# A change to a kernel

A Trainium2 kernel in Tile for eight cores. Each change is traced through the code before it is run; then its result is given, and at the end why.

## The inputs

From the reference program:

~~~python
kernel_name = 'mk_flamingo_gated_d1_seqx_r4_92af99'
~~~

The reference program's inputs, by name, type and shape, before any split over the cores:

~~~text
x: bfloat16 [4, 512, 512]
ctx_2048: bfloat16 [4, 512, 512]
g_xattn: bfloat16 [1]
g_ffn: bfloat16 [1]
L0_xattn_Wq: bfloat16 [512, 512]
L0_xattn_bq: bfloat16 [512]
L0_xattn_Wk: bfloat16 [512, 512]
L0_xattn_bk: bfloat16 [512]
L0_xattn_Wv: bfloat16 [512, 512]
L0_xattn_bv: bfloat16 [512]
L0_xattn_Wo: bfloat16 [512, 512]
L0_xattn_bo: bfloat16 [512]
L0_ffn_weight: bfloat16 [512, 512]
L0_ffn_scale_weight: bfloat16 [512]
L0_ffn_bias: bfloat16 [512]
~~~

## The kernel

This version passes the check below.

~~~python
import concourse.bass as bass
import concourse.tile as tile
from concourse import mybir
from concourse.replica_groups import get_cc_xor_peer_info
BF = mybir.dt.bfloat16
F32 = mybir.dt.float32
ALU = mybir.AluOpType
ACTF = mybir.ActivationFunctionType
AX = mybir.AxisListType
GROUP = [list(range(8))]
ALL8 = ("core_a", "core_b", "hbm")
def input_shard_spec():
    return {
        "x": (("core_a", "core_b"), "hbm", None),
        "ctx_2048": (("core_a", "core_b"), "hbm", None),
        "L0_xattn_Wq": (ALL8, None),
        "L0_xattn_Wk": (ALL8, None),
        "L0_xattn_Wv": (ALL8, None),
        "L0_xattn_Wo": (ALL8, None),
        "L0_ffn_weight": (ALL8, None),
        "L0_ffn_scale_weight": (ALL8,),
    }
def kernel(tc, ins, outs):
    nc = tc.nc
    ET = mybir.EngineType
    out = outs[0]
    with (
        tc.sbuf_pool(name="const", bufs=1) as cst,
        tc.sbuf_pool(name="work", bufs=2) as wk,
        tc.psum_pool(name="ptr", bufs=2) as ptr,
        tc.psum_pool(name="pmm", bufs=4) as pmm,
        tc.psum_pool(name="pres", bufs=2) as pres,
    ):
        x_flat = ins["x"][:, :, :].flatten_outer_dims().rearrange("(t p) d -> p t d", p=128)
        c_flat = ins["ctx_2048"][:, :, :].flatten_outer_dims().rearrange("(t p) d -> p t d", p=128)
        ctx = cst.tile([128, 2, 512], BF, name="ctx")
        xs = cst.tile([128, 2, 512], BF, name="xs")
        wkeys = {"k": "L0_xattn_Wk", "q": "L0_xattn_Wq", "v": "L0_xattn_Wv", "o": "L0_xattn_Wo", "f": "L0_ffn_weight"}
        wn = {k: cst.tile([128, 256], BF, name="wn_" + k) for k in wkeys}
        gg = cst.tile([128, 2], BF, name="gg")
        scr = cst.tile([128, 1], BF, name="scr")
        bias = cst.tile([128, 512], BF, name="bias")
        bias2 = cst.tile([128, 512], BF, name="bias2")
        wT = {k: cst.tile([128, 8, 256], BF, name="wT_" + k) for k in wkeys}
        recv = [cst.tile([128, 8, w], BF, name="recv%d" % i) for i, w in enumerate((512, 256, 256))]
        shared = [wT[k][:] for k in wkeys] + [r[:] for r in recv]
        with tc.collective(replica_groups=GROUP, shared_outs=shared, sems=10) as cc, tc.manual_schedule():
            def load_w(k):
                nc.sync.dma_start(out=wn[k][:], in_=ins[wkeys[k]][:, :].rearrange("o (h f) -> h o f", h=2))
            load_w("k")
            load_w("q")
            nc.sync.dma_start(out=ctx[:], in_=c_flat)
            nc.sync.dma_start(out=xs[:], in_=x_flat)
            load_w("v")
            load_w("o")
            load_w("f")
            nc.sync.dma_start(out=scr[:], in_=ins["L0_ffn_scale_weight"][:].unsqueeze(0).unsqueeze(2)
                              .broadcast_to([2, 64, 1]))
            ident = cst.tile([128, 128], BF, name="ident")
            mL = cst.tile([128, 4, 2, 16], BF, name="mL")
            mR = cst.tile([128, 16, 2, 16], BF, name="mR")
            epsv = cst.tile([128, 1], F32, name="epsv")
            negid = cst.tile([128, 128], BF, name="negid")
            blk1 = cst.tile([128, 128], BF, name="blk1")
            nc.vector.memset(ident[:], 0.0)
            nc.vector.memset(mR[:], 0.0)
            nc.vector.memset(bias[:], 0.0)
            nc.vector.memset(mL[:], 0.0)
            nc.vector.memset(epsv[:], 1e-5)
            nc.vector.memset(blk1[:], 0.0)
            for r in range(4):
                nc.vector.memset(blk1[32 * r:32 * r + 32, 32 * r:32 * r + 32], 1.0)
            nc.gpsimd.affine_select(out=ident[:], in_=ident[:], compare_op=ALU.not_equal, fill=1.0,
                                    base=0, pattern=[[-1, 128]], channel_multiplier=1)
            nc.vector.memset(bias2[:], 0.0)
            for i, k in enumerate("kqv"):
                nc.gpsimd.dma_start(out=bias[i:i + 1, :], in_=ins["L0_xattn_b" + k][:].unsqueeze(0))
            nc.sync.dma_start(out=bias2[0:1, :], in_=ins["L0_xattn_bo"][:].unsqueeze(0))
            nc.sync.dma_start(out=bias2[1:2, :], in_=ins["L0_ffn_bias"][:].unsqueeze(0))
            nc.vector.tensor_scalar(negid[:], ident[:], -1.0, None, op0=ALU.mult)
            tg = cst.tile([128, 2], F32, name="tg")
            gsel = cst.tile([128, 2], BF, name="gsel")
            scf = cst.tile([128, 1], F32, name="scf")
            def evac(eng, o, i):
                if eng == "a":
                    nc.scalar.copy(o, i)
                else:
                    nc.vector.tensor_copy(o, i)
            incs = []
            def share(k, sem, src, eng, paired):
                ps = ptr.tile([128, 4, 64], BF, name="tr", tag="tr")
                for c in range(2):
                    nc.tensor.transpose(ps[:, 2 * c:2 * c + 2, :].rearrange("p h o -> p (h o)"),
                                        src[:, c * 128:(c + 1) * 128], ident[:])
                ws = cst.tile([128, 4, 64], BF, name="ws_" + k)
                if paired:
                    evac(eng, ws[:].rearrange("p c (d e) -> p c d e", e=2), ps[:].rearrange("p c (e d) -> p c d e", e=2))
                else:
                    evac(eng, ws[:], ps[:])
                n = cc.remote_dma_broadcast_einops(wT[k][:], ws[:].rearrange("p c o -> p (c o)"),
                                                   remote_sem=sem, repeat="R p f -> S p R f")
                incs.append((sem, n, k))
            def wap(k, c):
                return wT[k][:].rearrange("p r (c o) -> p r c o", c=4)[:, :, (c % 2) * 2 + c // 2, :]
            def transpose_act(src, eng, name):
                dst = wk.tile([128, 4, 128], BF, name=name, tag=name)
                ps = ptr.tile([128, 4, 128], BF, name="tr", tag="tr")
                for c in range(4):
                    nc.tensor.transpose(ps[:, c, :], src[:, c * 128:(c + 1) * 128], ident[:])
                evac(eng, dst[:], ps[:])
                return dst
            def stats(src):
                st = wk.tile([128, 6], F32, name="st", tag="st")
                nc.vector.bn_stats(st[:], src)
                return moments(st[:])
            def moments(st):
                mv = wk.tile([128, 2], F32, name="mv", tag="mv")
                lv = wk.tile([128, 1], F32, name="lv", tag="lv")
                rs = wk.tile([128, 1], F32, name="rs", tag="rs")
                nc.vector.bn_aggr(mv[:], st)
                nc.scalar.activation(lv[:], mv[:, 1:2], ACTF.Ln, bias=epsv[:])
                nc.scalar.activation(rs[:], lv[:], ACTF.Exp, scale=-0.5)
                return mv, rs
            def project(actT, k, bi, name, eng="a"):
                ps = pmm.tile([128, 512], F32, name="mm", tag="mm")
                mms = [lambda c=c: nc.tensor.matmul(ps[:], actT[:, c, :], wap(k, c), start=c == 0, stop=False,
                                                    skip_group_check=True) for c in range(4)]
                mms.append(lambda: nc.tensor.matmul(
                    ps[:], ident[:, bi:bi + 1].broadcast_to([128, 128]),
                    bias[:].rearrange("p (a e d) -> p a d e", e=2, d=32), start=False, stop=True,
                    skip_group_check=True))
                def copy_out():
                    nat = wk.tile([128, 512], BF, name=name, tag=name)
                    evac(eng, nat[:], ps[:])
                    return nat
                return mms, copy_out
            def run(mms):
                for f in mms:
                    f()
            def to_heads(nat, name):
                o = wk.tile([128, 32, 16], BF, name=name, tag=name)
                nc.vector.transpose(o[:].rearrange("p t h -> p (t h)").bitcast(F32).rearrange("p (t a) -> p a t", a=8),
                                    nat[:].bitcast(F32).rearrange("p (a d) -> p a d", d=32))
                return o
            def v_pairs(vt):
                v2 = wk.tile([128, 16, 32], BF, name="v2", tag="v2")
                nc.vector.transpose(v2[:], vt[:].rearrange("p (a t) h -> p a (t h)", t=2))
                return v2
            def mask():
                s = pmm.tile([128, 16, 32], F32, name="mm", tag="mm")
                nc.tensor.matmul(s[:].rearrange("p a c -> p (a c)"), mL[:].rearrange("p r t h -> p (r t h)"),
                                 mR[:].rearrange("p a t g -> p (a t g)"), start=True, stop=True, skip_group_check=True)
                return s
            def quads(body):
                for p in range(16):
                    for r in range(4):
                        body(p, slice(32 * r, 32 * r + 32))
            def scores(s, qT, kT):
                q = qT[:].rearrange("p t h -> p (t h)")
                k = kT[:].rearrange("p t h -> p (t h)")
                quads(lambda p, rr: nc.tensor.matmul(s[rr, p, :], q[rr, 32 * p:32 * p + 32], k[rr, 32 * p:32 * p + 32],
                                                     start=False, stop=True, skip_group_check=True))
            def rowmax(s):
                mx = wk.tile([128, 16], BF, name="mx", tag="mx")
                nc.vector.tensor_reduce(mx[:], s[:], axis=AX.X, op=ALU.max)
                return mx
            def expo(s, mx):
                nc.tensor.matmul(s[:], negid[:], mx[:].unsqueeze(2).broadcast_to([128, 16, 32]), start=False,
                                 stop=True, skip_group_check=True)
                pr = wk.tile([128, 8, 32, 2], BF, name="pr", tag="pr")
                nc.scalar.activation(pr[:].rearrange("p a c e -> p a e c"),
                                     s[:].rearrange("p (a e) c -> p a e c", e=2), ACTF.Exp)
                return pr
            def p_transpose(pr):
                pT = wk.tile([128, 8, 32, 2], BF, name="pT", tag="pT")
                nc.vector.transpose(pT[:].rearrange("p a c e -> p (a c e)").bitcast(F32),
                                    pr[:].rearrange("p a c e -> p (a c e)").bitcast(F32))
                return pT
            def log_sums(pT):
                sm = pmm.tile([128, 512], F32, name="mm", tag="mm")
                nc.tensor.matmul(sm[:], blk1[:], pT[:].rearrange("p a c e -> p (a c e)"), start=True, stop=True)
                ls = wk.tile([128, 512], F32, name="ls", tag="ls")
                nc.scalar.activation(ls[:], sm[:], ACTF.Ln)
                return ls
            def inv(ls):
                rc = wk.tile([128, 8, 2, 32], F32, name="rc", tag="rc")
                nc.scalar.activation(rc[:].rearrange("p a e c -> p a c e"),
                                     ls[:].rearrange("p (a c e) -> p a c e", a=8, e=2), ACTF.Exp, scale=-1.0)
                return rc
            def pv_mm(vP, pT):
                pv = pmm.tile([128, 512], F32, name="mm", tag="mm")
                quads(lambda p, rr: nc.tensor.matmul(pv[rr, 32 * p:32 * p + 32], vP[rr, p, :], pT[rr, p // 2, :, p % 2],
                                                     start=True, stop=True, skip_group_check=True))
                return pv
            def attn_nat(pv, rc):
                o = wk.tile([128, 8, 32, 2], BF, name="o", tag="o")
                nc.vector.tensor_mul(o[:].rearrange("p a t e -> p t a e"),
                                     pv[:].rearrange("p (t a e) -> p t a e", a=8, e=2),
                                     rc[:].rearrange("p x y c -> p (x y c)").rearrange("p (t a e) -> p t a e", a=8, e=2))
                an = wk.tile([128, 512], BF, name="an", tag="an")
                nc.vector.transpose(an[:].bitcast(F32), o[:].rearrange("p a t e -> p (a t e)").bitcast(F32))
                return an
            res = [pres.tile([128, 512], F32, name="res", tag="res") for _ in range(2)]
            def warm(n):
                for _ in range(n):
                    nc.tensor.matmul(res[1][:], ident[:], mR[:].rearrange("p a t g -> p (a t g)"),
                                     start=True, stop=True, skip_group_check=True)
            nc.scalar.preload_act_table_set("natural_log_exp_and_others")
            warm(1)
            share("k", cc.sems[0], wn["k"], "v", True)
            share("q", cc.sems[1], wn["q"], "a", True)
            nc.gpsimd.dma_start(out=gg[:, 0:1], in_=ins["g_xattn"][:].unsqueeze(0).broadcast_to([128, 1]))
            nc.gpsimd.dma_start(out=gg[:, 1:2], in_=ins["g_ffn"][:].unsqueeze(0).broadcast_to([128, 1]))
            warm(2)
            cT = [transpose_act(ctx[:, t, :], "va"[t], "cT") for t in range(2)]
            share("v", cc.sems[2], wn["v"], "a", True)
            nc.gpsimd.affine_select(out=mL[:], in_=mL[:], compare_op=ALU.not_equal, fill=1.0,
                                    base=0, pattern=[[0, 4], [-1, 2], [0, 16]], channel_multiplier=1)
            nc.gpsimd.affine_select(out=mR[:], in_=mR[:], compare_op=ALU.not_equal, fill=-1e30,
                                    base=-1, pattern=[[0, 16], [1, 2], [0, 16]], channel_multiplier=1)
            xn = []
            st = [stats(xs[:, t, :]) for t in range(2)]
            for t in range(2):
                mv, rs = st[t]
                n = wk.tile([128, 512], BF, name="xn", tag="xn")
                nc.vector.tensor_scalar(n[:], xs[:, t, :], mv[:, 0:1], rs[:], op0=ALU.subtract, op1=ALU.mult)
                xn.append(n)
            def skip(ps, t, lo, hi):
                nc.tensor.matmul(ps, ident[:], xs[:, t, lo:hi], start=True, stop=False, skip_group_check=True)
            skip(res[0][:], 0, 0, 512)
            skip(res[1][:, 0:256], 1, 0, 256)
            for i, k in enumerate("kqv"):
                cc.wait_inc(incs[i][0], incs[i][1], acquire=[wT[k][:]])
            mk0, ck0 = project(cT[0], "k", 0, "kn")
            run(mk0)
            kn0 = ck0()
            xT0 = transpose_act(xn[0], "a", "xT")
            xT1 = transpose_act(xn[1], "v", "xT")
            mq0, cq0 = project(xT0, "q", 1, "qn")
            run(mq0)
            kT0 = to_heads(kn0, "kT")
            qn0 = cq0()
            mv0, cv0 = project(cT[0], "v", 2, "vn")
            run(mv0)
            qT0 = to_heads(qn0, "qT")
            s0 = mask()
            scores(s0, qT0, kT0)
            vn0 = cv0()
            mk1, ck1 = project(cT[1], "k", 0, "kn")
            run(mk1[:3])
            mx0 = rowmax(s0)
            pr0 = expo(s0, mx0)
            run(mk1[3:])
            vt0 = to_heads(vn0, "vt")
            vP0 = v_pairs(vt0)
            kn1 = ck1()
            mq1, cq1 = project(xT1, "q", 1, "qn")
            run(mq1[:3])
            pT0 = p_transpose(pr0)
            ls0 = log_sums(pT0)
            pv0 = pv_mm(vP0, pT0)
            run(mq1[3:])
            gm = cst.tile([128, 2], F32, name="gm")
            nc.vector.tensor_scalar(gm[:], gg[:], 40.0, None, op0=ALU.min)
            nc.scalar.activation(gm[:], gm[:], ACTF.Exp, scale=2.0)
            kT1 = to_heads(kn1, "kT")
            nc.vector.tensor_scalar(gm[:], gm[:], 1.0, None, op0=ALU.add)
            nc.vector.reciprocal(gm[:], gm[:])
            nc.vector.tensor_scalar(tg[:], gm[:], -2.0, 1.0, op0=ALU.mult, op1=ALU.add)
            rc0 = inv(ls0)
            qn1 = cq1()
            nc.vector.tensor_mul(scf[:], scr[:], tg[:, 1:2])
            nc.vector.tensor_mul(gsel[:], ident[:, 0:2], tg[:])
            wos = cst.tile([128, 256], BF, name="wos")
            wfs = cst.tile([128, 256], BF, name="wfs")
            nc.vector.tensor_scalar(wos[:].rearrange("p (a d e) -> p a d e", d=32, e=2),
                                    wn["o"][:].rearrange("p (a e d) -> p a d e", d=32, e=2), tg[:, 0:1], None,
                                    op0=ALU.mult)
            nc.vector.tensor_scalar(wfs[:], wn["f"][:], scf[:], None, op0=ALU.mult)
            share("o", cc.sems[3], wos, "v", False)
            share("f", cc.sems[3], wfs, "v", False)
            cc.wait_inc(cc.sems[3], incs[3][1] + incs[4][1], acquire=[wT["o"][:], wT["f"][:]])
            an0 = attn_nat(pv0, rc0)
            qT1 = to_heads(qn1, "qT")
            mv1, cv1 = project(cT[1], "v", 2, "vn")
            run(mv1)
            s1 = mask()
            scores(s1, qT1, kT1)
            aT0 = transpose_act(an0, "a", "aT")
            vn1 = cv1()
            mx1 = rowmax(s1)
            pr1 = expo(s1, mx1)
            vt1 = to_heads(vn1, "vt")
            pT1 = p_transpose(pr1)
            vP1 = v_pairs(vt1)
            def add_rows(ps, lo, hi, actT, k):
                i = "of".index(k)
                nc.tensor.matmul(ps, gsel[:, i:i + 1].broadcast_to([128, 128]), bias2[:, lo:hi],
                                 start=False, stop=False, skip_group_check=True)
                for c in range(4):
                    nc.tensor.matmul(ps, actT[:, c, :], wap(k, c)[:, lo // 64:hi // 64, :],
                                     start=False, stop=c == 3, skip_group_check=True)
            add_rows(res[0][:], 0, 512, aT0, "o")
            ls1 = log_sums(pT1)
            pv1 = pv_mm(vP1, pT1)
            def ln2(parts):
                st = wk.tile([128, len(parts), 6], F32, name="st2", tag="st2")
                for i, (ps, lo, hi) in enumerate(parts):
                    nc.vector.bn_stats(st[:, i, :], ps)
                mv, rs = moments(st[:])
                def normalise():
                    xn2 = wk.tile([128, 512], BF, name="xn2", tag="xn2")
                    for ps, lo, hi in parts:
                        nc.vector.tensor_scalar(xn2[:, lo:hi], ps, mv[:, 0:1], rs[:], op0=ALU.subtract, op1=ALU.mult)
                    return xn2
                return normalise
            norm0 = ln2([(res[0][:], 0, 512)])
            rc1 = inv(ls1)
            x20 = norm0()
            an1 = attn_nat(pv1, rc1)
            x2T0 = transpose_act(x20, "a", "x2T")
            aT1 = transpose_act(an1, "a", "aT")
            add_rows(res[0][:], 0, 512, x2T0, "f")
            nc.scalar.copy(recv[0][:, 0, :], res[0][:])
            resb = pmm.tile([128, 512], F32, name="mm", tag="mm")
            skip(resb[:, 0:256], 1, 256, 512)
            parts = [(res[1][:, 0:256], 0, 256), (resb[:, 0:256], 256, 512)]
            for ps, lo, hi in parts:
                add_rows(ps, lo, hi, aT1, "o")
            ov = out[:, :, :].flatten_outer_dims().rearrange("(r t p) f -> t p r f", r=8, t=2)
            def send(t, buf, cols, near, far):
                for arm in tc.SwitchCoreId([ET.Pool, ET.SP]):
                    rank = arm.logical % 8
                    if rank:
                        peer = get_cc_xor_peer_info(arm.logical, rank, node_id_4=arm.node_id_4)
                        cc.remote_dma(buf[:, rank, :], buf[:, 0, :], remote_sem=near if rank < 4 else far,
                                      pid=peer.peer_pid, routing_id=peer.peer_routing_id,
                                      dma_engine_mask=peer.peer_dma_mask)
                    else:
                        for sem, lo, hi in ((near, 1, 4), (far, 4, 8)):
                            total = 0
                            for r in range(lo, hi):
                                peer = get_cc_xor_peer_info(arm.logical + r, r, node_id_4=arm.node_id_4)
                                total += bin(peer.peer_dma_mask).count("1")
                            cc.wait_inc(sem, total, acquire=[buf[:, lo:hi, :]])
                        for lo, hi in ((0, 4), (4, 8)):
                            nc.sync.dma_start(out=ov[t][:, lo:hi, slice(*cols)], in_=buf[:, lo:hi, :])
            send(0, recv[0], (0, 512), cc.sems[4], cc.sems[5])
            x21 = ln2(parts)()
            x2T1 = transpose_act(x21, "a", "x2T")
            add_rows(*parts[0], x2T1, "f")
            nc.scalar.copy(recv[1][:, 0, :], parts[0][0])
            add_rows(*parts[1], x2T1, "f")
            nc.vector.tensor_copy(recv[2][:, 0, :], parts[1][0])
            send(1, recv[1], (0, 256), cc.sems[6], cc.sems[7])
            send(1, recv[2], (256, 512), cc.sems[8], cc.sems[9])
~~~

## The check

Each version is built for the chip and then run in the instruction-level simulator with its race detector on. The run must end, and the outputs must be finite and agree with the reference within bounds. A version can fail by a data race, a semaphore race, a deadlock, NaN or inf, wrong values, a read of memory that it has not written, or a refusal by the build. The simulator fills memory that was never written with NaN and refuses most reads of bytes that still belong to an earlier tile. Tile gives a tile its slot at its first write; tiles of one tag take their slots in the order in which the code first writes them, while other ready work may be reordered; a deadlock over slots is found when the kernel is built. The race detector takes semaphore waits and drains, with what follows from them, as order. Queue order serves between TensorE's matmuls and transposes, except in the row-tile case below; on another engine it does not order a compute instruction's write after an earlier compute instruction's read, whatever the distance. It also counts as data races, when nothing orders them, two engines on one PSUM bank and 32-partition quadrant, reads included; two matmuls from different row tiles of one tiling mode into one bank and quadrant; and two Pool instructions in which different Q7 cores both read or both write the same 16 partitions, the cores being counted from each operand's start partition. A wait on an engine's compute instruction covers its earlier compute instructions. Most reads of SBUF or PSUM bytes last written under another tensor's name are refused, padding included.

## Change 1, to the kernel above

~~~diff
--- before.py
+++ after.py
@@ -39,12 +39,12 @@
         wn = {k: cst.tile([128, 256], BF, name="wn_" + k) for k in wkeys}
         gg = cst.tile([128, 2], BF, name="gg")
         scr = cst.tile([128, 1], BF, name="scr")
-        bias = cst.tile([128, 512], BF, name="bias")
+        bias = [cst.tile([128, 512], BF, name="bkqv%d" % i) for i in range(3)]
         bias2 = cst.tile([128, 512], BF, name="bias2")
         wT = {k: cst.tile([128, 8, 256], BF, name="wT_" + k) for k in wkeys}
         recv = [cst.tile([128, 8, w], BF, name="recv%d" % i) for i, w in enumerate((512, 256, 256))]
         shared = [wT[k][:] for k in wkeys] + [r[:] for r in recv]
-        with tc.collective(replica_groups=GROUP, shared_outs=shared, sems=10) as cc, tc.manual_schedule():
+        with tc.collective(replica_groups=GROUP, shared_outs=shared, sems=11) as cc, tc.manual_schedule():
             def load_w(k):
                 nc.sync.dma_start(out=wn[k][:], in_=ins[wkeys[k]][:, :].rearrange("o (h f) -> h o f", h=2))
             load_w("k")
@@ -64,7 +64,8 @@
             blk1 = cst.tile([128, 128], BF, name="blk1")
             nc.vector.memset(ident[:], 0.0)
             nc.vector.memset(mR[:], 0.0)
-            nc.vector.memset(bias[:], 0.0)
+            for b in bias:
+                nc.vector.memset(b[:], 0.0)
             nc.vector.memset(mL[:], 0.0)
             nc.vector.memset(epsv[:], 1e-5)
             nc.vector.memset(blk1[:], 0.0)
@@ -74,10 +75,14 @@
                                     base=0, pattern=[[-1, 128]], channel_multiplier=1)
             nc.vector.memset(bias2[:], 0.0)
             for i, k in enumerate("kqv"):
-                nc.gpsimd.dma_start(out=bias[i:i + 1, :], in_=ins["L0_xattn_b" + k][:].unsqueeze(0))
+                nc.gpsimd.dma_start(out=bias[i][0:1, :], in_=ins["L0_xattn_b" + k][:].unsqueeze(0))
             nc.sync.dma_start(out=bias2[0:1, :], in_=ins["L0_xattn_bo"][:].unsqueeze(0))
             nc.sync.dma_start(out=bias2[1:2, :], in_=ins["L0_ffn_bias"][:].unsqueeze(0))
             nc.vector.tensor_scalar(negid[:], ident[:], -1.0, None, op0=ALU.mult)
+            halves = cst.tile([128, 128], F32, name="halves")
+            for h in range(2):
+                nc.vector.tensor_add(halves[:, 64 * h:64 * h + 64], ident[:, 0:64], ident[:, 64:128])
+            nc.vector.tensor_scalar(halves[:], halves[:], 0.5, None, op0=ALU.mult)
             tg = cst.tile([128, 2], F32, name="tg")
             gsel = cst.tile([128, 2], BF, name="gsel")
             scf = cst.tile([128, 1], F32, name="scf")
@@ -109,26 +114,32 @@
                     nc.tensor.transpose(ps[:, c, :], src[:, c * 128:(c + 1) * 128], ident[:])
                 evac(eng, dst[:], ps[:])
                 return dst
+            mvs = []
             def stats(src):
                 st = wk.tile([128, 6], F32, name="st", tag="st")
                 nc.vector.bn_stats(st[:], src)
                 return moments(st[:])
             def moments(st):
-                mv = wk.tile([128, 2], F32, name="mv", tag="mv")
+                mv = cst.tile([128, 2], F32, name="mvs%d" % len(mvs))
+                mvs.append(mv)
                 lv = wk.tile([128, 1], F32, name="lv", tag="lv")
                 rs = wk.tile([128, 1], F32, name="rs", tag="rs")
                 nc.vector.bn_aggr(mv[:], st)
                 nc.scalar.activation(lv[:], mv[:, 1:2], ACTF.Ln, bias=epsv[:])
                 nc.scalar.activation(rs[:], lv[:], ACTF.Exp, scale=-0.5)
                 return mv, rs
-            def project(actT, k, bi, name, eng="a"):
+            def project(actT, k, bi, name, eng="a", early=False):
                 ps = pmm.tile([128, 512], F32, name="mm", tag="mm")
-                mms = [lambda c=c: nc.tensor.matmul(ps[:], actT[:, c, :], wap(k, c), start=c == 0, stop=False,
-                                                    skip_group_check=True) for c in range(4)]
-                mms.append(lambda: nc.tensor.matmul(
-                    ps[:], ident[:, bi:bi + 1].broadcast_to([128, 128]),
-                    bias[:].rearrange("p (a e d) -> p a d e", e=2, d=32), start=False, stop=True,
-                    skip_group_check=True))
+                mms = [lambda c=c: nc.tensor.matmul(ps[:], actT()[:, c, :], wap(k, c), start=c == 0 and not early,
+                                                    stop=c == 3 and early, skip_group_check=True) for c in range(4)]
+                def add_bias():
+                    nc.tensor.matmul(ps[:], ident[:, 0:1].broadcast_to([128, 128]),
+                                     bias[bi][:].rearrange("p (a e d) -> p a d e", e=2, d=32), start=early,
+                                     stop=not early, skip_group_check=True)
+                if early:
+                    add_bias()
+                else:
+                    mms.append(add_bias)
                 def copy_out():
                     nat = wk.tile([128, 512], BF, name=name, tag=name)
                     evac(eng, nat[:], ps[:])
@@ -213,120 +224,145 @@
             nc.gpsimd.dma_start(out=gg[:, 1:2], in_=ins["g_ffn"][:].unsqueeze(0).broadcast_to([128, 1]))
             warm(2)
             cT = [transpose_act(ctx[:, t, :], "va"[t], "cT") for t in range(2)]
+            mv0, rs0 = stats(xs[:, 0, :])
             share("v", cc.sems[2], wn["v"], "a", True)
             nc.gpsimd.affine_select(out=mL[:], in_=mL[:], compare_op=ALU.not_equal, fill=1.0,
                                     base=0, pattern=[[0, 4], [-1, 2], [0, 16]], channel_multiplier=1)
             nc.gpsimd.affine_select(out=mR[:], in_=mR[:], compare_op=ALU.not_equal, fill=-1e30,
                                     base=-1, pattern=[[0, 16], [1, 2], [0, 16]], channel_multiplier=1)
-            xn = []
-            st = [stats(xs[:, t, :]) for t in range(2)]
-            for t in range(2):
-                mv, rs = st[t]
+            def normalise(t, mv, rs):
                 n = wk.tile([128, 512], BF, name="xn", tag="xn")
                 nc.vector.tensor_scalar(n[:], xs[:, t, :], mv[:, 0:1], rs[:], op0=ALU.subtract, op1=ALU.mult)
-                xn.append(n)
+                return n
             def skip(ps, t, lo, hi):
                 nc.tensor.matmul(ps, ident[:], xs[:, t, lo:hi], start=True, stop=False, skip_group_check=True)
+            xT = []
+            mk0, ck0 = project(lambda: cT[0], "k", 0, "kn", early=True)
+            mk1, ck1 = project(lambda: cT[1], "k", 0, "kn", early=True)
+            mq0, cq0 = project(lambda: xT[0], "q", 1, "qn", early=True)
+            mq1, cq1 = project(lambda: xT[1], "q", 1, "qn", early=True)
             skip(res[0][:], 0, 0, 512)
             skip(res[1][:, 0:256], 1, 0, 256)
             for i, k in enumerate("kqv"):
                 cc.wait_inc(incs[i][0], incs[i][1], acquire=[wT[k][:]])
-            mk0, ck0 = project(cT[0], "k", 0, "kn")
             run(mk0)
+            mv1, rs1 = stats(xs[:, 1, :])
             kn0 = ck0()
-            xT0 = transpose_act(xn[0], "a", "xT")
-            xT1 = transpose_act(xn[1], "v", "xT")
-            mq0, cq0 = project(xT0, "q", 1, "qn")
+            xn0 = normalise(0, mv0, rs0)
+            xT.append(transpose_act(xn0, "v", "xT"))
+            xn1 = normalise(1, mv1, rs1)
             run(mq0)
+            qn0 = cq0()
             kT0 = to_heads(kn0, "kT")
-            qn0 = cq0()
-            mv0, cv0 = project(cT[0], "v", 2, "vn")
-            run(mv0)
+            gm = cst.tile([128, 2], F32, name="gm")
+            nc.vector.tensor_scalar(gm[:], gg[:], 40.0, None, op0=ALU.min)
+            nc.scalar.activation(gm[:], gm[:], ACTF.Exp, scale=2.0)
+            xT.append(transpose_act(xn1, "a", "xT"))
+            mvv0, cv0 = project(lambda: cT[0], "v", 2, "vn")
+            run(mvv0)
+            s0 = mask()
             qT0 = to_heads(qn0, "qT")
-            s0 = mask()
+            nc.vector.tensor_scalar(gm[:], gm[:], 1.0, None, op0=ALU.add)
+            nc.vector.reciprocal(gm[:], gm[:])
+            nc.vector.tensor_scalar(tg[:], gm[:], -2.0, 1.0, op0=ALU.mult, op1=ALU.add)
+            nc.vector.tensor_mul(scf[:], scr[:], tg[:, 1:2])
+            nc.vector.tensor_mul(gsel[:], ident[:, 0:2], tg[:])
             scores(s0, qT0, kT0)
             vn0 = cv0()
-            mk1, ck1 = project(cT[1], "k", 0, "kn")
-            run(mk1[:3])
+            run(mk1)
+            kn1 = ck1()
+            wos = cst.tile([128, 256], BF, name="wos")
+            nc.vector.tensor_scalar(wos[:].rearrange("p (a d e) -> p a d e", d=32, e=2),
+                                    wn["o"][:].rearrange("p (a e d) -> p a d e", d=32, e=2), tg[:, 0:1], None,
+                                    op0=ALU.mult)
+            wf6 = cst.tile([128, 6], F32, name="wf6")
+            wfm = cst.tile([128, 2], F32, name="wfm")
+            wfs = cst.tile([128, 256], BF, name="wfs")
+            vt0 = to_heads(vn0, "vt")
             mx0 = rowmax(s0)
             pr0 = expo(s0, mx0)
-            run(mk1[3:])
-            vt0 = to_heads(vn0, "vt")
             vP0 = v_pairs(vt0)
-            kn1 = ck1()
-            mq1, cq1 = project(xT1, "q", 1, "qn")
-            run(mq1[:3])
+            run(mq1)
             pT0 = p_transpose(pr0)
             ls0 = log_sums(pT0)
             pv0 = pv_mm(vP0, pT0)
-            run(mq1[3:])
-            gm = cst.tile([128, 2], F32, name="gm")
-            nc.vector.tensor_scalar(gm[:], gg[:], 40.0, None, op0=ALU.min)
-            nc.scalar.activation(gm[:], gm[:], ACTF.Exp, scale=2.0)
-            kT1 = to_heads(kn1, "kT")
-            nc.vector.tensor_scalar(gm[:], gm[:], 1.0, None, op0=ALU.add)
-            nc.vector.reciprocal(gm[:], gm[:])
-            nc.vector.tensor_scalar(tg[:], gm[:], -2.0, 1.0, op0=ALU.mult, op1=ALU.add)
             rc0 = inv(ls0)
             qn1 = cq1()
-            nc.vector.tensor_mul(scf[:], scr[:], tg[:, 1:2])
-            nc.vector.tensor_mul(gsel[:], ident[:, 0:2], tg[:])
-            wos = cst.tile([128, 256], BF, name="wos")
-            wfs = cst.tile([128, 256], BF, name="wfs")
-            nc.vector.tensor_scalar(wos[:].rearrange("p (a d e) -> p a d e", d=32, e=2),
-                                    wn["o"][:].rearrange("p (a e d) -> p a d e", d=32, e=2), tg[:, 0:1], None,
-                                    op0=ALU.mult)
-            nc.vector.tensor_scalar(wfs[:], wn["f"][:], scf[:], None, op0=ALU.mult)
-            share("o", cc.sems[3], wos, "v", False)
-            share("f", cc.sems[3], wfs, "v", False)
-            cc.wait_inc(cc.sems[3], incs[3][1] + incs[4][1], acquire=[wT["o"][:], wT["f"][:]])
-            an0 = attn_nat(pv0, rc0)
+            kT1 = to_heads(kn1, "kT")
+            nc.vector.bn_stats(wf6[:], wn["f"][:])
+            nc.vector.bn_aggr(wfm[:], wf6[:])
+            share("o", cc.sems[3], wos, "a", False)
             qT1 = to_heads(qn1, "qT")
-            mv1, cv1 = project(cT[1], "v", 2, "vn")
-            run(mv1)
             s1 = mask()
             scores(s1, qT1, kT1)
+            mps = ptr.tile([128, 512], F32, name="tr", tag="tr")
+            nc.tensor.matmul(mps[:, 0:1], halves[:], wfm[:, 0:1], start=True, stop=True)
+            an0 = attn_nat(pv0, rc0)
+            mvv1, cv1 = project(lambda: cT[1], "v", 2, "vn")
+            run(mvv1)
+            nc.vector.tensor_copy(wfm[:, 1:2], mps[:, 0:1])
+            nc.vector.tensor_scalar(wfs[:], wn["f"][:], wfm[:, 1:2], scf[:], op0=ALU.subtract, op1=ALU.mult)
             aT0 = transpose_act(an0, "a", "aT")
+            share("f", cc.sems[4], wfs, "v", False)
+            for i, k in ((3, "o"), (4, "f")):
+                cc.wait_inc(incs[i][0], incs[i][1], acquire=[wT[k][:]])
+            mx1 = rowmax(s1)
             vn1 = cv1()
-            mx1 = rowmax(s1)
             pr1 = expo(s1, mx1)
             vt1 = to_heads(vn1, "vt")
+            def add_bias2(ps, lo, hi, i, stop):
+                nc.tensor.matmul(ps, gsel[:, i:i + 1].broadcast_to([128, 128]), bias2[:, lo:hi],
+                                 start=False, stop=stop, skip_group_check=True)
+            def add_o(ps, lo, hi, aT):
+                add_bias2(ps, lo, hi, 0, False)
+                for c in range(4):
+                    nc.tensor.matmul(ps, aT[:, c, :], wap("o", c)[:, lo // 64:hi // 64, :],
+                                     start=False, stop=c == 3, skip_group_check=True)
+            add_o(res[0][:], 0, 512, aT0)
+            vP1 = v_pairs(vt1)
             pT1 = p_transpose(pr1)
-            vP1 = v_pairs(vt1)
-            def add_rows(ps, lo, hi, actT, k):
-                i = "of".index(k)
-                nc.tensor.matmul(ps, gsel[:, i:i + 1].broadcast_to([128, 128]), bias2[:, lo:hi],
-                                 start=False, stop=False, skip_group_check=True)
-                for c in range(4):
-                    nc.tensor.matmul(ps, actT[:, c, :], wap(k, c)[:, lo // 64:hi // 64, :],
-                                     start=False, stop=c == 3, skip_group_check=True)
-            add_rows(res[0][:], 0, 512, aT0, "o")
             ls1 = log_sums(pT1)
             pv1 = pv_mm(vP1, pT1)
-            def ln2(parts):
+            def shifted(t, parts, mv, name):
+                nm = wk.tile([128, 1], F32, name="nm", tag="nm")
+                nc.gpsimd.tensor_scalar(nm[:], mv[:, 0:1], -1.0, 1.0, op0=ALU.mult, op1=ALU.mult)
+                rb = wk.tile([128, 512], BF, name="rb", tag="rb")
+                for ps, lo, hi in parts:
+                    nc.scalar.activation(rb[:, lo:hi], ps, ACTF.Identity, bias=nm[:])
+                return rb
+            def moments2(parts):
                 st = wk.tile([128, len(parts), 6], F32, name="st2", tag="st2")
                 for i, (ps, lo, hi) in enumerate(parts):
                     nc.vector.bn_stats(st[:, i, :], ps)
-                mv, rs = moments(st[:])
-                def normalise():
-                    xn2 = wk.tile([128, 512], BF, name="xn2", tag="xn2")
-                    for ps, lo, hi in parts:
-                        nc.vector.tensor_scalar(xn2[:, lo:hi], ps, mv[:, 0:1], rs[:], op0=ALU.subtract, op1=ALU.mult)
-                    return xn2
-                return normalise
-            norm0 = ln2([(res[0][:], 0, 512)])
+                return moments(st[:])[1]
+            def residual(parts):
+                rf = wk.tile([128, 512], F32, name="rf", tag="rf")
+                for ps, lo, hi in parts:
+                    add_bias2(ps, lo, hi, 1, True)
+                for ps, lo, hi in parts:
+                    nc.scalar.copy(rf[:, lo:hi], ps)
+                return rf
+            def ffn(ps, lo, hi, rT):
+                for c in range(4):
+                    nc.tensor.matmul(ps, rT[:, c, :], wap("f", c)[:, lo // 64:hi // 64, :],
+                                     start=c == 0, stop=c == 3, skip_group_check=True)
+            part0 = [(res[0][:], 0, 512)]
+            rb0 = shifted(0, part0, mv0, "rb")
+            rsd0 = moments2(part0)
             rc1 = inv(ls1)
-            x20 = norm0()
+            r2T0 = transpose_act(rb0, "a", "rT")
+            rf0 = residual(part0)
             an1 = attn_nat(pv1, rc1)
-            x2T0 = transpose_act(x20, "a", "x2T")
+            f0 = pmm.tile([128, 512], F32, name="mm", tag="mm")
+            ffn(f0[:], 0, 512, r2T0)
             aT1 = transpose_act(an1, "a", "aT")
-            add_rows(res[0][:], 0, 512, x2T0, "f")
-            nc.scalar.copy(recv[0][:, 0, :], res[0][:])
+            nc.vector.scalar_tensor_tensor(out=recv[0][:, 0, :], in0=f0[:], scalar=rsd0[:], in1=rf0[:],
+                                           op0=ALU.mult, op1=ALU.add)
             resb = pmm.tile([128, 512], F32, name="mm", tag="mm")
             skip(resb[:, 0:256], 1, 256, 512)
             parts = [(res[1][:, 0:256], 0, 256), (resb[:, 0:256], 256, 512)]
             for ps, lo, hi in parts:
-                add_rows(ps, lo, hi, aT1, "o")
+                add_o(ps, lo, hi, aT1)
             ov = out[:, :, :].flatten_outer_dims().rearrange("(r t p) f -> t p r f", r=8, t=2)
             def send(t, buf, cols, near, far):
                 for arm in tc.SwitchCoreId([ET.Pool, ET.SP]):
@@ -345,12 +381,15 @@
                             cc.wait_inc(sem, total, acquire=[buf[:, lo:hi, :]])
                         for lo, hi in ((0, 4), (4, 8)):
                             nc.sync.dma_start(out=ov[t][:, lo:hi, slice(*cols)], in_=buf[:, lo:hi, :])
-            send(0, recv[0], (0, 512), cc.sems[4], cc.sems[5])
-            x21 = ln2(parts)()
-            x2T1 = transpose_act(x21, "a", "x2T")
-            add_rows(*parts[0], x2T1, "f")
-            nc.scalar.copy(recv[1][:, 0, :], parts[0][0])
-            add_rows(*parts[1], x2T1, "f")
-            nc.vector.tensor_copy(recv[2][:, 0, :], parts[1][0])
-            send(1, recv[1], (0, 256), cc.sems[6], cc.sems[7])
-            send(1, recv[2], (256, 512), cc.sems[8], cc.sems[9])
+            rb1 = shifted(1, parts, mv1, "rb")
+            rsd1 = moments2(parts)
+            r2T1 = transpose_act(rb1, "a", "rT")
+            rf1 = residual(parts)
+            fs = [pmm.tile([128, 512], F32, name="mm", tag="mm") for _ in range(2)]
+            for i, (ps, lo, hi) in enumerate(parts):
+                ffn(fs[i][:, 0:256], lo, hi, r2T1)
+                nc.vector.scalar_tensor_tensor(out=recv[1 + i][:, 0, :], in0=fs[i][:, 0:256], scalar=rsd1[:],
+                                               in1=rf1[:, lo:hi], op0=ALU.mult, op1=ALU.add)
+            send(0, recv[0], (0, 512), cc.sems[5], cc.sems[6])
+            send(1, recv[1], (0, 256), cc.sems[7], cc.sems[8])
+            send(1, recv[2], (256, 512), cc.sems[9], cc.sems[10])
~~~

### Trace

1. Diff, in order.
- `bias` becomes three tiles `bkqv0..2`, each with its row 0 loaded; `sems` goes 10 to 11.
- New `halves` [128,128] F32.
- `moments` keeps `mv` in const tiles `mvs0..3`.
- `project` gains `early`, with the bias matmul first, and takes `actT` as a callable.
- Four early projections, so the order of tag `mm` (4 slots) changes.
- `wf6`, `wfm` and `mps` (tag `tr`) centre the FFN weight; o and f get sems[3] and sems[4].
- `shifted`, `residual`, `ffn` and `moments2` replace `ln2`; `nm` is a Pool operation.
- Output through `scalar_tensor_tensor`; the sends move to the end on sems[5..10].

2. Bias rows. `ident[:, 0:1].broadcast_to([128, 128])` selects row 0 for every projection. `bias[i][0:1, :]` fills row 0 of tile i, after `memset(b[:], 0.0)` wrote all 128 rows. `bi` is 0, 1, 2 for k, q, v, matching the DMA order "kqv". No unwritten row enters the contraction.

3. Early flags. With `early`, the bias has `start=True`; c=0 has `start=c == 0 and not early`, False; c=3 has stop True. In the v projections c=0 starts and the bias stops. The Trainium skill's PSUM page states that `first_mm` clears bits over one bank and the quadrants written; each `mm` tile is one 2 KiB bank, so other groups opening between bias and c=0 clear nothing here. All 512 columns are set by the bias, and c=0..3 add.

4. Late binding. `lambda: xT[0]` runs in `run(mq0)`, after the first `xT.append`; `xT[1]` is appended before `run(mq1)`. `cT` has two tiles in two slots. The lists are long enough on each call.

5. Can the `mm` slots lock? First writes: mk0, mk1, mq0, mq1, mvv0, s0, sm0, pv0, s1, mvv1, sm1, pv1, f0, resb, fs0, fs1. After four, all slots are taken. `ck0` frees mk0 and `cq0` frees mq0, both before mvv0. mvv0 and s0 then take those two, with mk1 and mq1 live: exactly four. If slots rotated strictly, s0 would want mk1's, freed by `ck1` after `run(mk1)`, which follows the mask on TensorE: a cycle. Slots are allocated from a free pool at first write, so s0 can take mq0's.

6. Rest of that tag. vn0 frees mvv0, kn1 frees mk1, pr0 frees s0; sm0 and pv0 come with only mq1 live. ls0 and qn1 free sm0 and mq1 before s1; live are pv0 and s1. an0 frees pv0, mvv1 enters. vn1 and pr1 free both before sm1 and pv1. an1 precedes f0, whose reader precedes resb. Then resb plus two fs is three. The maximum is four.

7. Tag `tr`, two slots: ..., xT0, xT1, share o, mps, aT0, share f, r2T0, aT1, r2T1. Share o is evacuated on ScalarE before aT0 is needed. mps is read by `tensor_copy(wfm[:, 1:2], mps[:, 0:1])`, before share f's transposes, which need `wfs` from that copy anyway. mps is 2 KiB, one bank; PSUM stays 2+4+2 = 8 banks.

8. Engine cycles around the middle. VectorE: ..., kT1, bn_stats, bn_aggr, qT1, an0, copy, wfs, ws_f evacuation, rowmax. TensorE: share o, mask, scores, mps, mvv1, aT0, share f, expo. an0 needs pv0 and rc0, both earlier. aT0 needs an0; share f needs wfs; expo needs mx1, which follows the ws_f evacuation. ScalarE: ws_o, aT0 evacuation, vn1, pr1. Each edge points backward in the code order.

9. Weight mean. `wn["f"]` holds output o, half h at partition 64h+o. `halves[k, 64h+j]` = 0.5·(ident[k,j]+ident[k,64+j]), so column 64h+j averages partitions j and 64+j: the mean over 512 features, on both halves. Both matmul operands are F32. `bn_aggr` writes both columns of `wfm`; column 1 is overwritten by the copy afterwards. `wfs` = (W − mean)·scf, with two F32 pointer scalars, and `tg` and `scf` are written well before.

10. Does the algebra keep LayerNorm? Centred weights sum to zero, so (r − c)·Wc equals (r − mean r)·W for any c. `shifted` uses c = mean of x, only to keep bf16 magnitudes small. `rsd` multiplies f; `rf` = residual + tg·bias through `gsel` column 1. scf already carries the gate. The sum matches the former result up to rounding.

11. res[0] accesses after `skip` (TensorE): add_o (TensorE), `shifted` read (ScalarE), `bn_stats` read (VectorE), bias add (TensorE), copy (ScalarE). All touch one bank under one tile; Tile's bank overlap tracking serialises pairs of engines within a tensor, reads included. The bias add follows both reads, so statistics exclude it. `start=False` adds where bits are set.

12. Operands. `nm` is SBUF to SBUF on Pool, no PSUM. `scalar_tensor_tensor` has one PSUM input (f0 or fs), `rf` in SBUF, scalar `rsd` [128,1]; VectorE allows one PSUM tensor. All SBUF tensor inputs start at partition 0. Identity sits beside exp and ln as filler in the table sets. fs, resb and res[1] are read only in columns 0:256, which are written; `rf` and `rb` are filled by both parts for t=1.

13. Lifetimes in `wk`, two slots: `rs` goes rs0, rs1, rsd0, rsd1; both normalises precede rsd0. `mv0` and `mv1` are read late by `shifted`, but they now live in const tiles with distinct names, so no later `moments` reuses them. `st2` is sized to its larger shape.

14. Semaphores. incs order is k, q, v, o, f; the loop `((3, "o"), (4, "f"))` waits on separate sems[3] and sems[4]. Sends use 5/6, 7/8, 9/10: index 10 is the last of 11. None is shared. Every recv column-0 write precedes its send. SBUF growth is a few KiB of small tiles, far from full.

15. Weighing. No fault follows from the traced lines. The riskiest new point is the slot taken by s0 while mk1 is held; free-pool allocation with `qn0 = cq0()` before `s0 = mask()` closes it, a deadlock at build being the residual danger. The second is the res[0] sharing, closed by bank tracking. The forecast is a pass.

Verdict before the run: it passes the check (chance of passing: 80 in 100).

### Result

The version passed the check.

## Why change 1 passed

A near version deadlocked:

~~~text
concourse.bass_interp.DeadlockException: Deadlock detected!
Tile bias2_121 (needed by I-164, InstMemset from kernel.py::76) is waiting for a slot of tag 'bias2' (without tag= or offset=, a tile's tag is its name) of pool 'const' (bufs=1); all of that tag's slots are held by bias2_120.
Tile tr_206 (needed by I-207, InstMatmult from kernel.py::114) is waiting for a slot of tag 'tr' (without tag= or offset=, a tile's tag is its name) of pool 'ptr' (bufs=2); all of that tag's slots are held by tr_182, tr_199.
If the tiles on a line above must be live at the same time, raise bufs= for their tag or give some of them another tag.
[cut]
~~~

From that version to this one:

~~~diff
--- before.py
+++ after.py
@@ -40,5 +40,5 @@
         gg = cst.tile([128, 2], BF, name="gg")
         scr = cst.tile([128, 1], BF, name="scr")
-        bias = [cst.tile([128, 512], BF, name="bias%d" % i) for i in range(3)]
+        bias = [cst.tile([128, 512], BF, name="bkqv%d" % i) for i in range(3)]
         bias2 = cst.tile([128, 512], BF, name="bias2")
         wT = {k: cst.tile([128, 8, 256], BF, name="wT_" + k) for k in wkeys}
@@ -121,5 +121,5 @@
                 return moments(st[:])
             def moments(st):
-                mv = cst.tile([128, 2], F32, name="mv%d" % len(mvs))
+                mv = cst.tile([128, 2], F32, name="mvs%d" % len(mvs))
                 mvs.append(mv)
                 lv = wk.tile([128, 1], F32, name="lv", tag="lv")
~~~

The easiest break was tile naming in the `const` pool. It has `bufs=1`, and the message states the rule: without `tag=`, a tile's tag is its name. Two live tiles of one name therefore compete for one slot.

The list is built with `name="bkqv%d" % i`, giving bkqv0, bkqv1 and bkqv2. None equals the other tile's `name="bias2"`, so each tile has its own slot.

The near version used `name="bias%d" % i`. Its third tile was also called bias2. The message shows bias2_121, needed by the InstMemset I-164, waiting while bias2_120 holds the only slot of tag 'bias2'. bias2_120 is the list's third tile, written first by the `for b in bias` memsets. It is read by the v projections, whose last matmul comes in `run(mvv1)`. That work depends on VectorE instructions written after `nc.vector.memset(bias2[:], 0.0)`, so the slot cannot come free.

The line about tr_206 is likely a consequence: readers of tr_182 and tr_199 sit behind the blocked memset. In the earlier kernel the tiles were named bias and bias2, so no names met. The build found the deadlock, so no program reached a chip.

The trace in hindsight. Right outcome, but the near version's danger was never tested. Step 1 records "three tiles `bkqv0..2`" and step 2 follows their rows; neither compares the names with `bias2` in the one-buffer pool. Only step 13 mentions distinct names, and only for `mvs`. The recounts hold: sixteen first writes of tag `mm`, at most four live, 2+4+2 = 8 banks, last semaphore index 10 of 11. Step 15 ranked the slot for s0 as riskiest; the pass settles that the build finds no deadlock there, and the simulator's detector accepted the accesses to res[0] in step 11. Those two steps rested on free-pool allocation and bank tracking.

To carry over. When a single tile becomes a list with generated names in a pool with `bufs=1`, expand every generated name and compare it with the other names in that pool, because an untagged tile's name is its tag.
